# A change to a kernel

A Trainium2 kernel in raw Bass. Each change is traced through the code before it is run; then its result is given, and at the end why.

## The inputs

From the reference program:

~~~python
kernel_name = 'mk_adaln_d4_jaxref_r8_b0dc43'
~~~

The reference program's inputs, by name, type and shape:

~~~text
L0_attn_x: float32 [16, 256, 128]
L0_attn_w_qkv: float32 [128, 384]
L0_attn_w_out: float32 [128, 128]
L0_attn_bandha_gate: float32 [16, 8]
L0_ffn_gate_w: float32 [64, 128]
L0_ffn_gate_bias: float32 [64]
L0_ffn_w_gate: float32 [64, 128, 64]
L0_ffn_w_up: float32 [64, 128, 64]
L0_ffn_w_down: float32 [64, 64, 128]
L0_c: float32 [16, 128]
L0_wmod: float32 [128, 768]
L1_attn_Wq: float32 [128, 256]
L1_attn_Wk: float32 [128, 256]
L1_attn_Wv: float32 [128, 256]
L1_attn_Wo: float32 [256, 128]
L1_attn_lambda_q1: float32 [16, 8]
L1_attn_lambda_k1: float32 [16, 8]
L1_attn_lambda_q2: float32 [16, 8]
L1_attn_lambda_k2: float32 [16, 8]
L1_attn_rms_scale: float32 [16]
L1_ffn_Wfc_s: float32 [128, 512]
L1_ffn_bfc_s: float32 [512]
L1_ffn_Wproj_s: float32 [512, 128]
L1_ffn_bproj_s: float32 [128]
L1_ffn_Wr: float32 [128, 8]
L1_ffn_Wfc: float32 [8, 128, 512]
L1_ffn_bfc: float32 [8, 512]
L1_ffn_Wproj: float32 [8, 512, 128]
L1_ffn_bproj: float32 [8, 128]
L1_c: float32 [16, 128]
L1_wmod: float32 [128, 768]
L2_attn_Wq: float32 [128, 128]
L2_attn_bq: float32 [128]
L2_attn_Wk: float32 [8, 128]
L2_attn_Wv: float32 [8, 128]
L2_attn_bv: float32 [8]
L2_attn_Wo: float32 [128, 128]
L2_attn_bo: float32 [128]
L2_ffn_g1: float32 [128]
L2_ffn_g2: float32 [128]
L2_ffn_wq: float32 [128, 128]
L2_ffn_wk: float32 [128, 32]
L2_ffn_wv: float32 [128, 32]
L2_ffn_wo: float32 [128, 128]
L2_ffn_gate: float32 [128, 4]
L2_ffn_w1: float32 [4, 128, 384]
L2_ffn_w2: float32 [4, 384, 128]
L2_ffn_w3: float32 [4, 128, 384]
L2_c: float32 [16, 128]
L2_wmod: float32 [128, 768]
L3_attn_ln1_w: float32 [128]
L3_attn_ln1_b: float32 [128]
L3_attn_wq: float32 [128, 128]
L3_attn_bq: float32 [128]
L3_attn_wk: float32 [128, 128]
L3_attn_bk: float32 [128]
L3_attn_wv: float32 [128, 128]
L3_attn_bv: float32 [128]
L3_attn_wo: float32 [128, 128]
L3_attn_bo: float32 [128]
L3_attn_ln2_w: float32 [128]
L3_attn_ln2_b: float32 [128]
L3_attn_fc_w: float32 [128, 512]
L3_attn_fc_b: float32 [512]
L3_attn_proj_w: float32 [512, 128]
L3_attn_proj_b: float32 [128]
L3_ffn_w_router: float32 [8, 128]
L3_ffn_w1: float32 [8, 128, 176]
L3_ffn_w2: float32 [8, 176, 128]
L3_ffn_w3: float32 [8, 128, 176]
L3_c: float32 [16, 128]
L3_wmod: float32 [128, 768]
~~~

## The kernel

This version passes the check below. Parts that the changes do not touch are left out, as marked.

~~~python
from contextlib import ExitStack
import numpy as np
import concourse.bass as bass
from concourse import mybir
P = 128
F32 = mybir.dt.float32
BF16 = mybir.dt.bfloat16
ALU = mybir.AluOpType
ACT = mybir.ActivationFunctionType
AX = mybir.AxisListType.X
NB, T, D = 16, 256, 128
NTOK = NB * T
HD = 8
# ... lines 14 to 69 left out
    def sb(self, name, shape, dt=F32, ctx=None):
        return (ctx or self.ctx).enter_context(self.nc.sbuf_tensor(name, shape, dt))
# ... lines 72 to 149 left out
    with ExitStack() as ctx:
        XS = c.sb("XO", [P, NG, G, D], ctx=ctx)
        o_turned, o_copied, o_out = c.sem("o_turned"), c.sem("o_copied"), c.sem("o_out")
        block = ctx.enter_context(nc.Block())
        @block.tensor
        def _(pe):
            for g in range(NG):
                if g >= 2:
                    pe.wait_ge(o_copied, g - 1)
                for k in range(G):
                    t = g * G + k
                    m = pe.transpose(b[g % 2][:, k * P:(k + 1) * P], c.XT[:, t * P:(t + 1) * P], c.ID)
                m.then_inc(o_turned, 1)
        @block.vector
        def _(v):
            for g in range(NG):
                v.wait_ge(o_turned, g + 1)
                v.tensor_copy(XS[:, g, :, :].rearrange("p k d -> p (k d)"), b[g % 2][:, :]).then_inc(o_copied, 1)
        @block.sync
        def _(sp):
            for g in range(NG):
                sp.wait_ge(o_copied, g + 1)
                sp.dma_start(ov[:, g * G:(g + 1) * G, :], XS[:, g, :, :]).then_inc(o_out, 16)
            sp.wait_ge(o_out, 16 * NG)
class Signal:
    def __init__(self, sem):
        self.sem, self.base, self.per = sem, 0, 1
    def value(self, b, k=None):
        return b * self.per + (self.base + (self.per if k is None else k))
def after(eng, signal, b, k=None):
    value = signal.value(b, k)
    if not isinstance(value, int) or value > 0:
        eng.wait_ge(signal.sem, value)
def signals(c, **per):
    found = []
    for name, n in per.items():
        s = c.free.pop() if c.free else Signal(c.sem(name))
        s.per = n
        found.append(s)
    return found
def close(c, found, n=NB):
    for s in found:
        s.base += n * s.per
    c.free.extend(reversed(found))
def attention_phase(c, cfg):
    nc, bank = c.nc, c.bank
    NH, HK, HV, VW = cfg["NH"], cfg["HK"], cfg["HV"], cfg["VW"]
    causal, rope, diff = cfg["causal"], cfg.get("rope"), cfg.get("diff")
    centered, eps = cfg["centered"], cfg["eps"]
    R = NH // 16
    KR = HD * min(HK, 16)
    QK = 2 if rope else R
    U = NH // 16
    DF = int(bool(diff))
    PK = 2 if VW == 8 else 1
    NU = NH // 4
    HG = NH // 2
    NS = NU // PK
    SV = HV if PK == 1 or HV == 16 else 2 * HV
    KROWS = P if causal else FREE
    R2 = cfg["CW"] // P
    OW = VW + 1
    kof = lambda h: h * HK // NH
    S_BANK, V_BANK = (bank[0], bank[1], bank[5]), bank[4]
    vof = lambda h: h * HV // NH
    vslot = lambda h: vof(h) if PK == 1 else (h ^ 1 if HV == 16 else 2 * vof(h) + 1 - h % 2)
    head = lambda p: p if PK == 1 else p // 8 * 8 + 2 * (p % 4) + p // 4 % 2
    NC = 3 * P if causal else 4 * P
    SCALE = float(HD) ** -0.5
    l = cfg["layer"]
    SRC, DST = cfg["src"], cfg["dst"]
    LEAD = cfg["lead"]
    with ExitStack() as ctx:
        sb = lambda name, shape, dt=F32: c.sb(cfg["name"] + name, shape, dt, ctx)
        QH = sb("QH", [KROWS, LEAD, NH, T], BF16)
        KH = sb("KH", [KROWS, LEAD, HK, T], BF16)
        VX = sb("VX", [P, LEAD, 2 * SV // PK, 2 * PK, 16])
        PR = sb("PR", [P, 8, NC])
        XC, SQ, XN = (sb(n, [P, T]) for n in ("XC", "SQ", "XN"))
        H = sb("H", [P, LEAD, T])
# ... lines 230 to 236 stand in the diff
        ZR = sb("ZR", [NH, T], BF16)
        GO = sb("GO", [1, 2])
        QC, KC = sb("QC", [P, T], BF16), sb("KC", [P, T], BF16)
        CTS = sb("CTS", [P, 2, T])
        RC = sb("RC", [P, 2, 4 * PK])
        CX = sb("CX", [P, LEAD, 2, cfg["CW"] // VW, VW])
        CTT = sb("CTT", [P, R2, T])
        TMP = sb("TMP", [P, T])
        WQ = sb("WQ", [P, (2 if rope else 1) * R * P])
        WK = sb("WK", [P, (2 if rope else 1) * (R * P if HK > 1 else HD)])
        WV = sb("WV", [P, SV * VW])
        WO = sb("WO", [P, R2, D])
        COL = sb("COL", [P, 4])
        if cfg.get("bv"):
            BV = sb("BV", [P, SV * VW])
        if cfg.get("gate"):
            HM, OH, SG, SGM, GATE = sb("HM", [P, P]), sb("OH", [P, T]), sb("SG", [P, 1]), sb("SGM", [P, P]), sb("GATE", [P, T])
        if diff:
            CX2 = sb("CX2", [P, 2, 4, VW])
            LQ = sb("LQ", [P, 4, 16, HD])
            LS, LE, NLAM = sb("LS", [P, 2, 16]), sb("LE", [P, 2, 16]), sb("NLAM", [P, 16])
            CSQ = sb("CSQ", [P, 2, 16, VW])
            CM, CR = sb("CM", [P, 2, 16]), sb("CR", [P, 2, 16])
        w_in, zeroed, vx_ones, sg_ready, sgm_ready, gate_mm, gate_ready, ls_ready, le_ready, lam_ready = (
            c.sem(cfg["name"][0:2] + n) if n in ("w_in", "zeroed", "vx_ones") else c.sem(n)
            for n in ("w_in", "zeroed", "vx_ones", "sg_ready", "sgm_ready", "gate_mm", "gate_ready",
                      "ls_ready", "le_ready", "lam_ready"))
        rows_in, rows_ready = c.sem(cfg["name"][0:2] + "rows_in"), c.sem(cfg["name"][0:2] + "rows_ready")
        S = signals(c, mean_ready=int(centered), xc_ready=int(centered), sq_ready=1, var_ready=1, ve_ready=1, rs_ready=1, dg_ready=1, bc_ready=1,
                    xn_ready=1, h_ready=1, qk_ready=QK, qk_copied=QK, half_ready=int(bool(rope)), rope_ready=int(bool(rope)),
                    hi_ready=R, res_ready=R, mid_ready=R, lo_ready=R, high_sent=32, mid_sent=32, parts_sent=16 * 10, high_sent_1=32 * (R - 1), mid_sent_1=32 * (R - 1), parts_sent_1=16 * 8 * (R - 1),
                    v_ready=1, v_copied=1, s_ready=NH, s_used=NH, nmq_ready=4 * int(causal), mt_ready=2, mhi_ready=2, mlo_ready=2, go=2,
                    st_ready=NH, p_ready=NH, pv_done=NU, ct_ready=NS, t_ready=NS, rc_ready=NS, cx_ready=NS,
                    dif_ready=2 * NS * DF, csq_ready=DF, cm_ready=2 * DF, cr_ready=DF, cxn_ready=DF,
                    ctt_ready=1, ctt_copied=1, o_ready=1, tmp_ready=1, x_updated=int(bool(cfg.get("bo"))))
        (mean_ready, xc_ready, sq_ready, var_ready, ve_ready, rs_ready, dg_ready, bc_ready, xn_ready, h_ready, qk_ready,
         qk_copied, half_ready, rope_ready, hi_ready, res_ready, mid_ready, lo_ready, high_sent_0, mid_sent_0, parts_sent_0, high_sent_1, mid_sent_1, parts_sent_1,
         v_ready, v_copied, s_ready, s_used, nmq_ready, mt_ready, mhi_ready, mlo_ready, go, st_ready, p_ready, pv_done, ct_ready, t_ready, rc_ready,
         cx_ready, dif_ready, csq_ready, cm_ready, cr_ready, cxn_ready, ctt_ready, ctt_copied,
         o_ready, tmp_ready, x_updated) = S
        high_sent, mid_sent = (high_sent_0, high_sent_1)[:R], (mid_sent_0, mid_sent_1)[:R]
        parts_sent, m_sent = (parts_sent_0, parts_sent_1)[:R], c.maxima_sent
        f_ready = rope_ready if rope else qk_copied
        loads = [(WQ[:, :], cfg["wq"]), (WK[:, :], cfg["wk"]), (WV[:, :], cfg["wv"]),
                 (WO[:, :, :].rearrange("p r d -> p (r d)"), cfg["wo"])]
        for n, key in enumerate(("bq", "bo", "cscale", "gain")):
            loads.append((COL[:, n:n + 1], cfg.get(key) or "zero"))
        if cfg.get("bv"):
            loads.append((BV[:, :], cfg["bv"]))
        if cfg.get("gate"):
            loads += [(HM[:, :], "headmask"), (OH[:, :], "phases"), (SG[:, :], cfg["gate"])]
        if diff:
            loads += [(LQ[:, n, :, :].rearrange("p h d -> p (h d)"), f"lam{n}") for n in range(4)]
        NW = 16 * len(loads)
        if PK == 2:
            v_place = lambda j: VX[:, j, :, 1:3, 0:VW]
            v_source = bank[6][:, 0:2 * SV * VW].rearrange("p (m a d) -> p m a d", a=2, d=VW)
        else:
            v_place = lambda j: VX[:, j, :, 0, 0:VW]
            v_source = bank[6][:, 0:2 * SV * VW].rearrange("p (m d) -> p m d", d=VW)
        has = lambda stage, t: not isinstance(t, int) or 0 <= t + stage < NB
        tok = lambda b: slice(b * T, (b + 1) * T) if isinstance(b, int) else bass.ds(b * T, T)
        one = lambda b: slice(b, b + 1) if isinstance(b, int) else bass.ds(b, 1)
        LOOPED = (NB - 1 - LEAD) // LEAD * LEAD
        def steps(eng, step):
            for t in range(-LEAD, 1):
                step(t, t % LEAD)
            with eng.Fori(0, LOOPED // LEAD) as i:
                for k in range(1, LEAD + 1):
                    step(i * LEAD + k, k % LEAD)
            for t in range(LOOPED + 1, NB + 1):
                step(t, t % LEAD)
        L_QK = [4 * n * U for n in range(QK)] if diff else [2 * n * U for n in range(QK)]
        L_V = L_QK[-1] + 2 * U
        L_SPLIT = [4] if rope else [L_QK[r] + 2 for r in range(R)]
        L_MEAN = L_V + 2
        L_SQ = L_MEAN + 2 if centered else L_MEAN
        L_VAR = L_SQ + U
        L_VE = L_VAR + 1
        L_DG = L_VE + U
        L_BC = L_DG + 1
        L_XN = L_BC + 1
        L_H = L_XN + 1
        L_SCORES, N_SCORES = cfg["first_score"], cfg["score_slots"]
        heads_at = lambda h: range(*(min(max(k - L_SCORES, 0), N_SCORES) * NH // N_SCORES for k in (h, h + 1)))
        scored_at = lambda h: [(a, n) for a in (1, 2) for n in heads_at(h - (a - 1) * NH)]
        L_NMQ = cfg["nmq"]
        L_MT = [n + 2 for n in L_NMQ]
        L_HALF = [n + 3 for n in L_NMQ]
        ahead = lambda h, at: [(g, 1 - n // NH) for g, n in enumerate(at) if n % NH == h]
        burst_at = lambda h: ((h - 5) // 4 % NU, 0 if h >= 5 else -1) if h % 4 == 1 else None
        copy_at = {(4 * PK * (s + 1) + 2) % NH: (s, (4 * PK * (s + 1) + 2) // NH) for s in range(NS)}
        turn_at = {4 * PK * (s + 1) + 4: s for s in range(NS)}
        turned_at = {p + 1: s for p, s in turn_at.items()}
        late = lambda h, at: [(s, p // NH) for p, s in at.items() if p % NH == h]
        L_LAST = 4 * PK * NS + 4 - NH
        L_COMBINE = L_LAST + 2
        L_CTT = L_COMBINE + 8 if diff else L_LAST + 2
        L_OUT, L_TMP = L_CTT + 1, L_CTT + (1 if diff else 2)
        turned_users = [(p % NH, 0, -(p // NH), cx_ready, s + 1) for s, p in enumerate(4 * PK * (s + 1) + 4 for s in range(NS))]
        bank7_users = sorted(turned_users + [(L_OUT, 1, -1, tmp_ready, 1)]
                             + [(n % NH, 2, 1 - n // NH, mlo_ready, g + 1) for g, n in enumerate(L_MT)], key=lambda u: u[:2])
        def bank7_free(pe, t, h, order):
            place = [n for n, u in enumerate(bank7_users) if u[:2] < (h, order)]
            place = place[-1] if place else -1
            for back in range(len(bank7_users)):
                slot, kind, offset, signal, k = bank7_users[(place - back) % len(bank7_users)]
                offset -= place - back < 0
                if not isinstance(t, int):
                    after(pe, signal, t + offset, k)
                    return
                if 0 <= t + offset < NB:
                    after(pe, signal, t + offset, k)
        nc.disable_value_cache = True
        block = ctx.enter_context(nc.Block())
        @block.sync
        def _(sp):
            for dst, src in ((QC, "qrows"), (KC, "krows")):
                sp.dma_start(dst[32:P, :].bitcast(F32), c.ins[src if causal or dst is KC else "norows"]).then_inc(rows_in, 16)
            for dst, src in loads:
                sp.dma_start(dst, c.ins[src]).then_inc(w_in, 16)
            def step(t, m):
                if isinstance(t, int) and t <= 0 and has(LEAD - 1, t):
                    sp.wait_ge(zeroed, 2)
                    sp.wait_ge(rows_ready, 4 * (t + LEAD - 1) + 2)
                if has(LEAD - 1, t):
# ... lines 363 to 368 stand in the diff
                        first_q, first_k = (0, 2, 4), (0, 1, 3)
                        for a, ready, sent in ((0, hi_ready, high_sent[r]), (1, mid_ready, mid_sent[r]), (2, lo_ready, parts_sent[r])):
                            after(sp, ready, b, r + 1)
# ... lines 372 to 379 stand in the diff
                                if pair[0] == a and n != first_q[a]:
                                    sp.dma_start(QH[group(n), j, heads, :], QH[group(first_q[a]), j, heads, :]).then_inc(parts_sent[r].sem, 16)
                                if pair[1] == a and n != first_k[a]:
                                    sp.dma_start(KH[group(n), j, kheads, :], KH[group(first_k[a]), j, kheads, :]).then_inc(parts_sent[r].sem, 16)
            steps(sp, step)
        @block.gpsimd
        def _(pool):
            nc.gpsimd.memset(ZR[:, :], 0.0).then_inc(zeroed, 1)
            nc.gpsimd.memset(QKF[:, :, :], 0.0).then_inc(zeroed, 1)
            nc.gpsimd.memset(VX[:, :, :, :, :], 0.0).then_inc(zeroed, 1)
            pool.wait_ge(zeroed, 3)
            ones = VX[:, :, :, 1:3, VW:OW] if PK == 2 else VX[:, :, :, 1:2, 0:1]
            nc.gpsimd.memset(ones, 1.0).then_inc(vx_ones, 1)
            def step(t, m):
                for h in range(NH):
                    if has(LEAD, t):
                        b = t + LEAD
                        if h == L_VE:
                            after(pool, ve_ready, b)
                            after(pool, dg_ready, b - 1)
                            nc.gpsimd.tensor_tensor(RS[:, :], VE[:, :], c.HALF[:, 0:2], ALU.pow).then_inc(rs_ready.sem, 1)
                    if has(LEAD - 1, t):
                        b = t + LEAD - 1
                        for n in range(2 if rope else 0):
                            if h == L_QK[n] + 1:
                                after(pool, qk_copied, b, n + 1)
                                nc.gpsimd.tensor_tensor(QKF[:, n, :], RES[:, 0, :], RES[:, 1, :], ALU.add)\
                                    .then_inc((half_ready, rope_ready)[n].sem, 1)
                        for r in range(R):
# ... lines 409 to 418 stand in the diff
                            after(pool, mlo_ready, t + a, g + 1)
                            after(pool, go, t + a, g)
                            nc.gpsimd.tensor_tensor(GO[:, :], c.HALF[0:1, 0:2], c.HALF[0:1, 0:2], ALU.add).then_inc(go.sem, 1)
                            for n in range(2):
                                pool.dma_start(QH[MAX0 + n:MAX0 + n + 1, (m + a) % LEAD, g * HG:(g + 1) * HG, :], M2[:, g, n, :])\
                                    .then_inc(m_sent[g].sem, 16)
                    if diff and has(-1, t) and h == L_COMBINE:
                        after(pool, cm_ready, t - 1)
                        nc.gpsimd.tensor_tensor(CR[:, :, :].rearrange("p a h -> p (a h)"), CM[:, :, :].rearrange("p a h -> p (a h)"),
                                                c.HALF[:, 0:32], ALU.pow).then_inc(cr_ready.sem, 1)
            steps(pool, step)
        @block.scalar
        def _(act):
            if cfg.get("gate"):
                act.wait_ge(w_in, NW)
                nc.scalar.activation(SG[:, :], SG[:, :], ACT.Sigmoid).then_inc(sg_ready, 1)
            if diff:
                act.wait_ge(ls_ready, 2)
                nc.scalar.activation(LE[:, :, :], LS[:, :, :], ACT.Exp).then_inc(le_ready, 1)
            def copy_set(b, s):
                after(act, pv_done, b, PK * (s + 1))
                after(act, t_ready, b, s - 1)
                nc.scalar.copy(CTS[:, s % 2, :], V_BANK[:, 0:T]).then_inc(ct_ready.sem, 1)
            def step(t, m):
                for h in range(NH):
                    if has(LEAD, t):
                        b = t + LEAD
                        if h == L_SQ:
                            if centered:
                                after(act, xc_ready, b)
                            after(act, var_ready, b - 1)
                            nc.scalar.activation(SQ[:, :], XC[:, :] if centered else SRC[:, tok(b)], ACT.Square)\
                                .then_inc(sq_ready.sem, 1)
                        if h == L_H:
                            after(act, xn_ready, b)
                            after(act, v_ready, b - LEAD)
                            scale, shift = (c.MOD[:, l, 1, one(b)], c.MOD[:, l, 0, one(b)]) if centered else (COL[:, 3:4], 0.0)
                            nc.scalar.activation(H[:, m, :], XN[:, :], ACT.Identity, bias=shift, scale=scale).then_inc(h_ready.sem, 1)
                    if has(LEAD - 1, t):
                        b = t + LEAD - 1
                        if h == L_V + 1 and not cfg.get("bv"):
                            after(act, v_ready, b)
                            if isinstance(b, int) and b == 0:
                                act.wait_ge(vx_ones, 1)
                            after(act, pv_done, b - LEAD)
                            nc.scalar.copy(v_place((m + LEAD - 1) % LEAD), v_source).then_inc(v_copied.sem, 1)
# ... lines 465 to 475 stand in the diff
                            after(act, dif_ready, b)
                            nc.scalar.activation(CSQ[:, :, :, :], CX[:, (m - 1) % LEAD, :, :, :], ACT.Square).then_inc(csq_ready.sem, 1)
                    if has(0, t):
                        after(act, st_ready, t, h + 1)
                        if h % 4 == 0:
                            after(act, pv_done, t, h // 4 - 1)
                        nc.scalar.activation(PR[:, h % 8, :], bank[2 + h % 2][:, 0:NC], ACT.Exp, scale=SCALE)\
                            .then_inc(p_ready.sem, 1)
                    if h in copy_at and has(-copy_at[h][1], t):
                        copy_set(t - copy_at[h][1], copy_at[h][0])
                    for g, a in ahead(h, L_HALF):
                        if has(a, t):
                            b = t + a
                            after(act, mt_ready, b, g + 1)
                            after(act, m_sent[g], b - 1)
                            nc.scalar.copy(M2[:, g, 0, :], bank[7][0:HG, 0:T]).then_inc(mhi_ready.sem, 1)
                    if has(-1, t):
                        b = t - 1
                        if h == L_CTT:
                            after(act, ctt_ready, b)
                            after(act, o_ready, b - 1)
                            nc.scalar.activation(CTT[:, :, :].rearrange("p r t -> p (r t)"), bank[7][:, 0:R2 * T], ACT.Identity,
                                                 scale=COL[:, 2:3] if diff else 1.0).then_inc(ctt_copied.sem, 1)
            steps(act, step)
        @block.tensor
        def _(pe):
            pe.wait_ge(w_in, NW)
            if cfg.get("gate"):
                pe.wait_ge(sgm_ready, 1)
                pe.matmul(bank[6][:, 0:T], SGM[:, :], OH[:, :], start=True, stop=True).then_inc(gate_mm, 1)
                pe.wait_ge(gate_ready, 1)
            def scores(b, j, h):
                after(pe, s_used, b, max(h - 2, 0))
                if h % 16 == 0:
                    after(pe, parts_sent[h // 16], b)
                if h == 0 and isinstance(b, int) and b < LEAD:
                    pe.wait_ge(rows_ready, 4 + 4 * b)
                o = S_BANK[h % 3]
                q = lambda n, rows=KROWS: QH[0:rows, j, h, n * P:(n + 1) * P]
                k = lambda n, rows=KROWS: KH[0:rows, j, kof(h), n * P:(n + 1) * P]
                if causal:
                    pe.matmul(o[:, 0:P], q(0), k(0), start=True, stop=True)
                    pe.matmul(o[:, P:2 * P], q(1, FREE), k(0, FREE), start=True, stop=True)
                    mm = pe.matmul(o[:, 2 * P:3 * P], q(1), k(1), start=True, stop=True)
                else:
                    k = KH[0:FREE, j, kof(h), :]
                    pe.matmul(o[:, 0:T], q(0), k, start=True, stop=True)
                    mm = pe.matmul(o[:, T:2 * T], q(1), k, start=True, stop=True)
                mm.then_inc(s_ready.sem, 1)
            def scores_t(b, j, p):
                after(pe, p_ready, b, p - 1)
                if p % HG == 0:
                    after(pe, m_sent[p // HG], b)
                h = head(p)
                o = bank[2 + p % 2]
                k = lambda n, rows=KROWS: KH[0:rows, j, kof(h), n * P:(n + 1) * P]
                q = lambda n, rows=KROWS: QH[0:rows, j, h, n * P:(n + 1) * P]
                if causal:
                    pe.matmul(o[:, 0:P], k(0), q(0), start=True, stop=True)
                    pe.matmul(o[:, P:2 * P], k(0, FREE), q(1, FREE), start=True, stop=True)
                    mm = pe.matmul(o[:, 2 * P:3 * P], k(1), q(1), start=True, stop=True)
                else:
                    q = QH[0:FREE, j, h, :]
                    pe.matmul(o[:, 0:T], k(0), q, start=True, stop=True)
                    mm = pe.matmul(o[:, T:2 * T], k(1), q, start=True, stop=True)
                mm.then_inc(st_ready.sem, 1)
            def values(b, j, u):
                s, a = u // PK, u % PK
                after(pe, p_ready, b, 4 * u + 4)
                if a == 0:
                    after(pe, ct_ready, b, s)
                for n in range(2):
                    for g in range(4):
                        p = 4 * u + g
                        v = vslot(head(p))
                        x = v % PK * 2
                        w = VX[:, j, n * (SV // PK) + v // PK, x:x + 2, :].rearrange("p q x -> p (q x)")
                        o = V_BANK[32 * g:32 * g + 32, P if n and causal else 0:T]
                        rhs = PR[:, p % 8, n * T:min(NC, n * T + T)]
                        mm = pe.matmul(o, w, rhs, start=(a == 0 and n == 0), stop=(a == PK - 1 and n == 1), skip_group_check=True)
# ... lines 556 to 561 left out
            def step(t, m):
                for h in range(NH):
# ... lines 564 to 568 left out
                    if has(LEAD - 1, t):
                        b, j = t + LEAD - 1, (m + LEAD - 1) % LEAD
                        for n in range(QK):
                            if h == L_QK[n]:
# ... lines 573 to 578 left out
                                else:
                                    pe.matmul(bank[6][:, 0:T], WQ[:, n * P:(n + 1) * P], H[:, j, :], start=True, stop=True)
                                    mm = pe.matmul(bank[6][0:KR, T:2 * T], WK[:, n * P:n * P + KR], H[:, j, :], start=True, stop=True)
# ... lines 582 to 644 left out
        def _(v):
            def fill(j, parts):
                if j == 0:
                    v.wait_ge(rows_in, 32)
                for part in parts:
                    rows = (slice(32, 64), slice(64, KROWS))[part // 2]
                    dst, src, n = ((QH, QC, NH), (KH, KC, HK))[part % 2]
# ... lines 652 to 660 left out
            if diff:
# ... lines 662 to 665 left out
                v.scalar_tensor_tensor(NLAM[:, :], LE[:, 1, :], -0.8, LE[:, 0, :], ALU.add, ALU.subtract).then_inc(lam_ready, 1)
# ... lines 667 to 696 left out
            def step(t, m):
                for h in range(NH):
                    if has(LEAD - 1, t):
                        b = t + LEAD - 1
                        for n in range(QK):
                            if h == L_QK[n] + 1:
# ... lines 703 to 705 left out
                                if rope:
# ... lines 707 to 710 left out
                                    v.tensor_tensor(RES[:, 0, :], bank[6][:, 0:T], c.CST[:, C_COS:C_COS + T], ALU.mult)
                                    v.tensor_tensor(RES[:, 1, :], bank[6][:, T:2 * T], c.CST[:, C_SIN:C_SIN + T], ALU.mult)\
# ... lines 713 to 715 left out
                                if cfg.get("gate"):
                                    v.tensor_tensor(QKF[:, 0, :], bank[6][:, 0:T], GATE[:, :], ALU.mult)
                                elif cfg.get("bq"):
                                    v.tensor_scalar(QKF[:, 0, :], bank[6][:, 0:T], COL[:, 0:1], None, ALU.add)
                                else:
                                    v.tensor_copy(QKF[:, 0, :], bank[6][:, 0:T])
                                v.tensor_copy(QKF[0:KR, 1, :], bank[6][0:KR, T:2 * T]).then_inc(qk_copied.sem, 1)
# ... lines 723 to 729 left out
                    if has(LEAD, t):
                        b = t + LEAD
                        if h == L_MEAN + 1 and centered:
                            after(v, mean_ready, b)
                            after(v, xn_ready, b - 1)
                            v.tensor_tensor(XC[:, :], SRC[:, tok(b)], bank[6][:, 0:T], ALU.subtract).then_inc(xc_ready.sem, 1)
# ... lines 736 to 752 left out
                    for g, a in ahead(h, L_NMQ) if causal else ():
                        if has(a, t):
                            b, heads = t + a, slice(g * HG, (g + 1) * HG)
                            after(v, s_used, b, HG * (g + 1))
                            after(v, mt_ready, b - 1, g + 1)
                            v.tensor_copy(NMQ[:, 0, heads], NM3[:, heads, 0]).then_inc(nmq_ready.sem, 1)
                            v.tensor_tensor(NMQ[:, 1, heads], NM3[:, heads, 1], NM3[:, heads, 2], ALU.min).then_inc(nmq_ready.sem, 1)
# ... lines 760 to 785 left out
                    for g, a in ahead(h, L_HALF):
                        if has(a, t):
                            after(v, mhi_ready, t + a, g + 1)
                            v.tensor_tensor(M2[:, g, 1, :], bank[7][0:HG, 0:T], M2[:, g, 0, :], ALU.subtract).then_inc(mlo_ready.sem, 1)
# ... lines 790 to 803 left out
def norm_phase(c, cfg, NT, LG=None, prefetch=()):
# ... lines 805 to 809 left out
    with ExitStack() as ctx:
        sb = lambda name, shape, dt=F32: c.sb(cfg["name"] + "n" + name, shape, dt, ctx)
# ... lines 812 to 891 left out
        def _(v):
            for t in range(NG + 4):
# ... lines 894 to 905 left out
                if 0 <= g < NG:
# ... lines 907 to 910 left out
                    for n in (0, 1):
                        made = v.tensor_scalar(XN[:, g % 2, n, :], place(g, n),
                                               MV[:, g % 2, n, 0:1] if centered else 0.0, RS[:, g % 2, n:n + 1], ALU.subtract, ALU.mult)
# ... lines 914 to 930 left out
def combine_phase(c, cfg, LG, CB3, CBF):
# ... lines 932 to 934 left out
    with ExitStack() as ctx:
        sb = lambda nm, shape, dt=F32: c.sb(name + "c" + nm, shape, dt, ctx)
        PB, W = sb("PB", [P, N, E]), sb("W", [P, N, E])
        R1, R2, R3, R4 = (sb(f"R{k}", [P, N]) for k in range(4))
# ... lines 939 to 965 left out
        def _(act):
# ... lines 967 to 971 left out
            for k in range(NK + 1):
                if k < NK:
# ... lines 974 to 978 left out
                    if CBF is not None:
                        nc.scalar.copy(CBF[0:E, t], o)
                    nc.scalar.copy(CB3[0:EP, pl, t], o).then_inc(r_hi, 1)
                if k >= 1:
# ... lines 983 to 986 left out
                    nc.scalar.copy(TM[0:EP, k % 2, :], TR[0:EP, k % 2, :]).then_inc(r_tm, 1)
                    act.wait_ge(r_tm, b0["tm"] + k)
                    nc.scalar.copy(CB3[32:32 + EP, pl, t], TM[0:EP, k % 2, :]).then_inc(r_mid, 1)
# ... lines 990 to 1009 left out
        def _(v):
# ... lines 1011 to 1067 left out
            else:
                then(v.tensor_reduce(R1[:, :], LG[:, :, 0:E], AX, ALU.max))
                then(v.tensor_tensor(PB[:, :, :], LG[:, :, 0:E], bc3(R1[:, :], E), ALU.subtract))
# ... lines 1071 to 1084 left out
            for k in range(NK + 1):
                if k < NK:
# ... lines 1087 to 1090 left out
                    v.tensor_tensor(TR[0:EP, (k + 1) % 2, :], bank[4 + k % 4][0:EP, :], CB3[0:EP, pl, t], ALU.subtract)\
                        .then_inc(r_res, 1)
                if k >= 1:
                    pl, t = piece(k - 1)
                    v.wait_ge(r_tm, b0["tm"] + k)
                    v.tensor_tensor(CB3[64:64 + EP, pl, t], TR[0:EP, k % 2, :], TM[0:EP, k % 2, :], ALU.subtract).then_inc(r_lo, 1)
# ... lines 1097 to 1115 left out
        sb = lambda nm, shape, dt=F32: c.sb(name + "e" + nm, shape, dt, ctx)
# ... lines 1117 to 1262 left out
        sb = lambda nm, shape, dt=F32: c.sb("l" + nm, shape, dt, ctx)
# ... lines 1264 to 1421 left out
        sb = lambda nm, shape, dt=F32: c.sb(cfg["name"] + nm, shape, dt, ctx)
# ... lines 1423 to 1438 left out
def sparse_ffn(c, cfg):
# ... lines 1440 to 1444 left out
    with ExitStack() as outer:
# ... lines 1446 to 1453 left out
        with ExitStack() as ctx:
# ... lines 1455 to 1506 left out
            def _(act):
                nc.scalar.activation(PB[:, :, :], LG[:, :, :], ACT.Sigmoid).then_inc(pb_ready.sem, 1)
                for g in range(8):
                    after(act, x_turned, 0, g + 1)
                    nc.scalar.copy(XTM[:, 4 * g:4 * g + 4, 0:D], bank[g % 2][:, :].rearrange("p (n d) -> p n d", n=4)).then_inc(x_copied.sem, 1)
# ... lines 1512 to 1631 left out
        with ExitStack() as ctx:
# ... lines 1633 to 1706 left out
            def _(act):
                for t in range(NQ + 1):
                    q = t
                    if q < NQ:
# ... lines 1711 to 1713 left out
                        nc.scalar.copy(XT4[:, q % 2, :, :].rearrange("p k t -> p (k t)"), bank[q % 2][:, :]).then_inc(turned_copied.sem, 1)
# ... lines 1715 to 1773 left out
def routed_ffn(c, cfg):
# ... lines 1775 to 1782 left out
    with ExitStack() as outer:
# ... lines 1784 to 1792 left out
        with ExitStack() as ctx:
# ... lines 1794 to 1829 left out
            def _(act):
                after(act, shifted, 0, 1)
                nc.scalar.activation(PB[:, :, :], PB[:, :, :], ACT.Exp).then_inc(exp_done.sem, 1)
                for g in range(8):
                    after(act, x_turned, 0, g + 1)
                    rows = bank[g % 2][:, :].rearrange("p (n d) -> p n d", n=4)
                    nc.scalar.copy(XTM[:, 0, 4 * g:4 * g + 4, 0:D], rows)
                    nc.scalar.copy(XTM[:, 1, 4 * g:4 * g + 4, 0:D], rows).then_inc(x_copied.sem, 1)
                for g in range(8):
                    after(act, w_turned, 0, g + 1)
                    nc.scalar.copy(CBF[0:E, tok(g, 512)], bank[2 + g % 2][0:E, :]).then_inc(w_copied.sem, 1)
# ... lines 1841 to 1861 left out
            def _(v):
# ... lines 1863 to 1868 left out
                v.tensor_tensor(PB[:, :, :], LG[:, :, :], bc3(R1[:, :]), ALU.subtract).then_inc(shifted.sem, 1)
# ... lines 1870 to 1900 left out
                then(v.tensor_tensor(BASE[:, :], CUM[:, 1, :], NF[:, :], ALU.subtract))
                then(v.tensor_scalar(BASE[:, :], BASE[:, :], float(TILE), 1.0, ALU.mult, ALU.add))
                then(v.tensor_tensor(SUM[:, 1, :, :], SUM[:, 1, :, :], bcn(BASE[:, :]), ALU.add))
                then(v.tensor_tensor(SUM[:, 1, :, :], SUM[:, 1, :, :], bank[5][:, 0:N * E].rearrange("p (n e) -> p n e", e=E), ALU.subtract))
# ... lines 1905 to 1908 left out
                then(v.tensor_tensor(RP[:, 1, :], R1[:, :], RP[:, 0, :], ALU.subtract))
# ... lines 1910 to 2093 left out
def layout(x):
    f = lambda a: np.ascontiguousarray(np.asarray(a))
    heads = lambda w, n: f(w.reshape(-1, n // 16, 16, HD).transpose(0, 1, 3, 2).reshape(w.shape[0], -1))
# ... lines 2097 to 2102 left out
    i["wq0"], i["wk0"], i["wo0"] = heads(w[:, 0:D], 16), heads(w[:, D:2 * D], 16), f(x["L0_attn_w_out"])
# ... lines 2104 to 2115 left out
    i["wq1"], i["wk1"], i["wv1"] = heads(x["L1_attn_Wq"], 32), heads(x["L1_attn_Wk"], 32), f(x["L1_attn_Wv"])
# ... lines 2117 to 2120 left out
    i["wq2"], i["wk2"], i["wv2"], i["wo2"] = heads(x["L2_attn_Wq"].T, 16), f(x["L2_attn_Wk"].T), f(np.tile(x["L2_attn_Wv"].T, 2)), f(x["L2_attn_Wo"].T)
# ... lines 2122 to 2126 left out
    i["wq4"] = f(np.concatenate([heads(wq, 16), heads(swap(wq), 16)], 1))
    i["wk4"] = f(np.concatenate([heads(wk, 16), heads(swap(wk), 16)], 1))
# ... lines 2129 to 2181 left out
~~~

## The check

Each version is built for the chip and then run in the instruction-level simulator with its race detector on. The run must end, and the outputs must be finite and agree with the reference within bounds. A version can fail by a data race, a semaphore race, a deadlock, NaN or inf, wrong values, a read of memory that it has not written, or a refusal by the build. The simulator fills memory that was never written with NaN and refuses most reads of bytes that still belong to an earlier tile.

## Change 1, to the kernel above

~~~diff
--- before.py
+++ after.py
@@ -230,7 +230,8 @@
         VE, RS, DG = sb("VE", [P, 2]), sb("RS", [P, 2]), sb("DG", [P, 2, P])
         QKF = sb("QKF", [P, 2, T])
         RES = sb("RES", [P, 2, T])
-        SPL = sb("SPL", [P, R, 3, 2, T], BF16)
+        SPLS = 2 if LEAD % 2 == 0 else 1
+        SPL = sb("SPL", [P, SPLS, R, 3, 2, T], BF16)
         NM3 = sb("NM3", [P, NH, 3])
         NMQ = sb("NMQ", [P, 2, NH])
         M2 = sb("M2", [HG, 2, 2, T], BF16)
@@ -363,6 +364,8 @@
                     b, j = t + LEAD - 1, (m + LEAD - 1) % LEAD
                     for r in range(R):
                         after(sp, st_ready, b - LEAD)
+                        if SPLS == 2:
+                            after(sp, parts_sent[r], b - 1)
                         heads = slice(16 * r, 16 * r + 16)
                         kheads = slice(16 * r, 16 * r + min(HK, 16))
                         group = lambda n: slice(HD * n, HD * n + HD)
@@ -372,8 +375,8 @@
                             if r == a == 0:
                                 for z in range(2):
                                     sp.dma_start(QH[MAX0 + z:MAX0 + z + 1, j, :, :], ZR[:, :]).then_inc(parts_sent[0].sem, 16)
-                            sp.dma_start(QH[group(first_q[a]), j, heads, :], SPL[:, r, a, 0, :]).then_inc(sent.sem, 16)
-                            sp.dma_start(KH[group(first_k[a]), j, kheads, :], SPL[0:KR, r, a, 1, :]).then_inc(sent.sem, 16)
+                            sp.dma_start(QH[group(first_q[a]), j, heads, :], SPL[:, j % SPLS, r, a, 0, :]).then_inc(sent.sem, 16)
+                            sp.dma_start(KH[group(first_k[a]), j, kheads, :], SPL[0:KR, j % SPLS, r, a, 1, :]).then_inc(sent.sem, 16)
                         for a, sent in ((0, high_sent[r]), (1, mid_sent[r])):
                             after(sp, sent, b)
                             for n, pair in enumerate(PAIRS):
@@ -409,10 +412,10 @@
                             if h == L_SPLIT[r]:
                                 after(pool, hi_ready, b, r + 1)
                                 after(pool, lo_ready, b, r)
-                                nc.gpsimd.tensor_tensor(RES[:, :, :], QKF[:, :, :], SPL[:, r, 0, :, :], ALU.subtract)\
+                                nc.gpsimd.tensor_tensor(RES[:, :, :], QKF[:, :, :], SPL[:, (m + LEAD - 1) % SPLS, r, 0, :, :], ALU.subtract)\
                                     .then_inc(res_ready.sem, 1)
                                 after(pool, mid_ready, b, r + 1)
-                                nc.gpsimd.tensor_tensor(SPL[:, r, 2, :, :], RES[:, :, :], SPL[:, r, 1, :, :], ALU.subtract)\
+                                nc.gpsimd.tensor_tensor(SPL[:, (m + LEAD - 1) % SPLS, r, 2, :, :], RES[:, :, :], SPL[:, (m + LEAD - 1) % SPLS, r, 1, :, :], ALU.subtract)\
                                     .then_inc(lo_ready.sem, 1)
                     for g, a in ahead(h, L_HALF):
                         if has(a, t):
@@ -465,11 +468,11 @@
                         for r in range(R):
                             if h == L_SPLIT[r]:
                                 after(act, f_ready, b, None if rope else r + 1)
-                                after(act, parts_sent[r], b - 1)
-                                nc.scalar.copy(SPL[:, r, 0, :, :], QKF[:, :, :]).then_inc(hi_ready.sem, 1)
+                                after(act, parts_sent[r], b - SPLS)
+                                nc.scalar.copy(SPL[:, (m + LEAD - 1) % SPLS, r, 0, :, :], QKF[:, :, :]).then_inc(hi_ready.sem, 1)
                             if h == L_SPLIT[r] + 2:
                                 after(act, res_ready, b, r + 1)
-                                nc.scalar.copy(SPL[:, r, 1, :, :], RES[:, :, :]).then_inc(mid_ready.sem, 1)
+                                nc.scalar.copy(SPL[:, (m + LEAD - 1) % SPLS, r, 1, :, :], RES[:, :, :]).then_inc(mid_ready.sem, 1)
                     if has(-1, t):
                         b = t - 1
                         if diff and h == L_COMBINE:
~~~

### Trace

1. The hunks in order.
   - Allocation: `SPL` goes from `[P, R, 3, 2, T]` to `[P, SPLS, R, 3, 2, T]` in BF16, with `SPLS` 2 for an even `LEAD` and 1 otherwise.
   - Sync, first: a new `after(sp, parts_sent[r], b - 1)` when `SPLS == 2`.
   - Sync, second: the two DMAs out of `SPL` gain the index `j % SPLS`.
   - GpSimd: the residual and the low part index `SPL` with `(m + LEAD - 1) % SPLS`.
   - ScalarE: the wait on `parts_sent[r]` goes from `b - 1` to `b - SPLS`, and the high and middle copies gain the slot index.

2. Allocation. Per partition a slot takes R·3·2·256·2 bytes, which is 3072 for R = 1 and 6144 for R = 2. An even `LEAD` adds exactly that. `LEAD` and the other resident tensors are not all printed, so no total can be formed, and the growth is small beside `QH` (with NH = 16 and `LEAD` = 2 it takes 16384 bytes). `SPLS` is defined on the line before its first use, and the closures read it later. A space refusal has no printed support.

3. Do all engines pick the same slot for a block b? `steps` calls `step(t, t % LEAD)` for constant t, and `step(i * LEAD + k, k % LEAD)` in the loop, so m is t modulo `LEAD` in both. With b = t + LEAD - 1, j = (m + LEAD - 1) % LEAD = b % LEAD. On sync the slot is `j % SPLS`. On the other two engines it is `(m + LEAD - 1) % SPLS`.
   - `LEAD` = 2: t = -1, m = 1, b = 0 gives j = 0 and slot 0; on the others (1+1) % 2 = 0. t = 0, m = 0, b = 1 gives slot 1 in both.
   - Loop trip i = 3, k = 2: t = 8, m = 0, b = 9, j = 1, slot 1 in both.
   - Last block: b = 15, t = 14, m = 0, slot 1.
   - `LEAD` = 4: m = 2, j = 5 % 4 = 1, slot 1; the other form gives 5 % 2 = 1.
   - An odd `LEAD` has `SPLS` = 1, so every slot is 0.
   Because 2 divides `LEAD`, reducing modulo `LEAD` first keeps the parity. The index is a Python number in the dynamic loop too. The slots agree.

4. Who writes each slot before its first read? For b: ScalarE writes part 0 and raises `hi_ready`; GpSimd reads part 0 after `hi_ready`; ScalarE writes part 1 after `res_ready`; GpSimd waits `mid_ready`, reads part 1 and writes part 2, raising `lo_ready`. Sync reads part a only after `after(sp, ready, b, r + 1)`. All use the slot of the same b, so block 1 reads slot 1 only after writing it. Shapes are still `[P, 2, T]` for the engines and `[P, T]` or `[KR, T]` for the DMAs; dim 0 remains the partition dim, and all operands stay in SBUF.

5. Is a slot free when rewritten? ScalarE writes part 0 for b after `parts_sent[r]` of b - 2. `parts_sent_0` has 160 per block, and value(b) is base + 160·(b + 1). For b = 2 the wait is base + 160, for b = 9 base + 1280, for b = 15 base + 2240. For b = 0 and 1 it is base - 160 and base, which earlier phases have reached or which is skipped.
   Does this cover the DMAs counted on `high_sent` and `mid_sent`, which also read `SPL`? Sync runs `after(sp, sent, b)` for each of the two before it issues that part's copies, which add to `parts_sent`, so the full 160 needs high and middle to have landed. The low pair counts on `parts_sent` itself. The ten increments are two zero rows, two low DMAs and six copies; for r = 1 the zero rows fall away and eight remain, matching 16·8.
   Part 1 and part 2 of b come after part 0 through `hi_ready` and `res_ready`. The rewrite is ordered.

6. Can a semaphore wait be met by the wrong increments? ScalarE now lets the high part of b start while the DMAs of b - 1 are still in flight. The Trainium skill's DMA page warns that two DMAs in flight on one semaphore can satisfy a count before the first has fully landed. Without a further wait, sync could issue the zero rows of b while block b - 1 still lacks increments. The new line stands before every DMA of that r: `after(sp, parts_sent[r], b - 1)`. For b = 1 it waits base + 160, for b = 9 base + 1440, for b = 15 base + 2400. Thus no increment of b starts before all of b - 1 has arrived, and the wait for b - 2 on ScalarE and for b on TensorE in `scores` each name one exact total. `high_sent` and `mid_sent` are waited for b on sync itself before b + 1 is issued. With `SPLS` = 1 the old ScalarE wait supplies this order. The semaphore question closes on the added line.

7. Does the added wait make a cycle? When sync reaches b it has already issued every DMA of b - 1, including both r halves, since `step` issues them in program order. Those copies wait only on earlier DMAs. The wait at b = 0 equals base, already reached in an earlier phase or skipped as 0. ScalarE waits for an older block than before, so it blocks less. No cycle appears.

8. What else relied on `hi_ready` of b implying that the copies of b - 1 were sent?
   - `RES`: GpSimd writes it after `hi_ready` b and `lo_ready` of b's earlier parts; its previous readers are ScalarE's middle copy, waited by `mid_ready`, and its own subtraction. `lo_ready(b, 0)` covers block b - 1. It stays ordered.
   - `QKF`: VectorE's guards before its writes are left out. Its write of b comes before the moved wait (through `f_ready`), so that wait never protected the write.
   - `QH` and `KH` slot j: sync keeps `after(sp, st_ready, b - LEAD)`, which guards reuse.
   - `MAX0` rows: GpSimd's DMAs go through `mlo_ready`, which follows scores that waited `parts_sent` of the block; the zero rows of that block are counted there.
   - `h == L_SPLIT[r] + 2`: the middle copy needs `res_ready` of the same b and so follows the high copy.
   Every printed dependency still has a wait.

9. Is any use of `SPL` left with the old rank? Every printed use has the new index. Left-out lines cannot be judged.

10. Weighing. The riskiest new access is the zero-row DMA of block b adding to `parts_sent` while block b - 1 might be unfinished; sync's `after(sp, parts_sent[r], b - 1)` closes it. The riskiest memory access, ScalarE rewriting slot b % 2, closes on `after(act, parts_sent[r], b - SPLS)`. The remaining exposure is the SBUF total, which cannot be formed. The forecast is a pass.

Verdict before the run: it passes the check (chance of passing: 88 in 100).

### Result

The version passed the check. It also gave the right result on a Trainium2 chip.

## Why change 1 passed

A near version failed with a semaphore race:

~~~text
SemaphoreRace: PE (I-2999) waits for semaphore $152 parts_sent >= 160, which can be met by SP (I-224) (incremented it to 16), SP (I-225) (incremented it to 32), SP (I-232) (incremented it to 48), SP (I-233) (incremented it to 64), SP (I-235) (incremented it to 80), SP (I-236) (incremented it to 96), SP (I-237) (incremented it to 112), SP (I-238) (incremented it to 128), SP (I-240) (incremented it to 144), SP (I-241) (incremented it to 160) and also by SP (I-232) (incremented it to 48), SP (I-233) (incremented it to 64), SP (I-235) (incremented it to 80), SP (I-236) (incremented it to 96), SP (I-237) (incremented it to 112), SP (I-238) (incremented it to 128), SP (I-240) (incremented it to 14 [cut]
~~~

From that version to this one:

~~~diff
--- before.py
+++ after.py
@@ -365,4 +365,6 @@
                     for r in range(R):
                         after(sp, st_ready, b - LEAD)
+                        if SPLS == 2:
+                            after(sp, parts_sent[r], b - 1)
                         heads = slice(16 * r, 16 * r + 16)
                         kheads = slice(16 * r, 16 * r + min(HK, 16))
~~~

The place most open to breakage is `parts_sent`. Ten DMAs of 16 bring it up by 160 per block for `r = 0`: two zero rows, two low parts, six copies. TensorE's `after(pe, parts_sent[h // 16], b)` must mean that this block's ten landed.

Before the change, ScalarE's wait for `b - 1` held back the high part of b. Sync waits `hi_ready` before its first DMA of b, so blocks could not overlap on the count. The two slots relax that wait to `b - SPLS`; the added `after(sp, parts_sent[r], b - 1)` restores the order on sync itself. With one slot, ScalarE's wait still does it.

The near version lacked only that line. The message says PE's `parts_sent >= 160` can be met by the ten from SP `I-224` to `I-241`, and also by a set that starts at `I-232`, without `I-224` and `I-225`. These two are likely the zero rows, their place likely taken by the next block's; the message is cut there.

The rule, in the message and in the Trainium skill's DMA page: a count that a later DMA not included in it, in flight with an earlier one, can help to fill does not show that the earlier landed. Slot reuse is held separately by `after(act, parts_sent[r], b - SPLS)`.

The trace in hindsight. The forecast was right. Step 6 decided it: it found that ScalarE's relaxed wait lets block b's DMAs meet the count of b - 1, named the zero rows, and closed on the added sync wait. Its totals recount: base + 160, base + 1440 and base + 2400 for b = 1, 9 and 15, as do step 5's base + 1280 and base + 2240.

Step 8 rested on left-out lines for the `QKF` guards and for the TensorE lines between `mlo_ready` and the scores. Its account of `RES` and `QKF` is incomplete for `rope`, where VectorE also writes `RES` and GpSimd's add reads it to write `QKF`; both come before the moved wait through `rope_ready`, so the conclusion stands. Step 2 could form no SBUF total; the pass settles that the build had room.

To carry over. When a single buffer becomes two slots and a producer's wait is relaxed from the previous block to the one before it, check whether that wait also kept two blocks' DMA increments apart on a shared semaphore, and which line on the issuing queue now does so.
